# A change to a kernel

A Trainium2 kernel in raw Bass. Each change is traced through the code before it is run; then its result is given, and at the end why.

## The inputs

From the reference program:

~~~python
kernel_name = 'mk_hybrid_d1_jaxref_r4_e9aa7d'
~~~

The reference program's inputs, by name, type and shape:

~~~text
L0_attn_a_x: float32 [8, 512, 256]
L0_attn_a_w_qkv: float32 [256, 3072]
L0_attn_a_w_conv: float32 [16, 1, 13, 1]
L0_attn_a_w_fc: float32 [1024, 256]
L0_attn_a_b_fc: float32 [256]
L0_attn_b_Wq: float32 [256, 256]
L0_attn_b_Wk: float32 [256, 256]
L0_attn_b_Wv: float32 [256, 256]
L0_attn_b_Wo: float32 [256, 256]
L0_ffn_v_first: float32 [4, 512, 256]
L0_ffn_capital_shares: float32 [3]
L0_ffn_ln1_w: float32 [256]
L0_ffn_ln1_b: float32 [256]
L0_ffn_ln2_w: float32 [256]
L0_ffn_ln2_b: float32 [256]
L0_ffn_Wr: float32 [256, 256]
L0_ffn_Wv: float32 [256, 256]
L0_ffn_Wo: float32 [256, 256]
L0_ffn_Ws: float32 [256, 256]
L0_ffn_K_rwkv: float32 [2, 256, 1024]
L0_ffn_V_rwkv: float32 [2, 1024, 256]
L0_ffn_conf_rwkv: float32 [2, 256]
L0_ffn_W1: float32 [256, 256]
L0_ffn_W2: float32 [256, 256]
L0_ffn_W3: float32 [256, 256]
L0_ffn_conf_trans: float32 [256]
L0_ffn_w_diff: float32 [256]
L0_ffn_W_aff: float32 [256, 3]
L0_ffn_W_bridge: float32 [256, 256]
~~~

## The kernel

This version passes the check below. Parts that the changes do not touch are left out, as marked.

~~~python
from contextlib import ExitStack
import concourse.bass as bass
import numpy as np
from concourse import mybir
from concourse.alu_op_type import AluOpType as ALU
F32 = mybir.dt.float32
F32R = mybir.dt.float32r
BF16 = mybir.dt.bfloat16
ACT = mybir.ActivationFunctionType
AX_X = mybir.AxisListType.X
MAX_ALL = bass.bass_isa.ReduceOp.max
P = 128
B, T, C = 8, 512, 256
# ... lines 14 to 17 left out
HA, DA, M = 16, 64, 64
LG = T // M
NP = HA // 2
# ... lines 21 to 25 left out
HB, DB = 16, 16
QUAD = 4
EXPERTS = 3
# ... lines 29 to 35 left out
        self.data = [ctx.enter_context(nc.psum_tensor(f"bank{b}", [P, T], F32)) for b in range(8)]
# ... lines 37 to 42 left out
        self.before = list(banks.used)
# ... lines 44 to 49 left out
    def data(self, *name):
        return self.banks.data[self.place[name][0]]
    def filled(self, *name):
        return self.banks.bank_full[self.place[name][0]]
    def released(self, *name):
        return self.banks.bank_free[self.place[name][0]]
    def full(self, it, *name):
        b, k = self.place[name]
        return self.banks.bank_full[b], self.before[b] + it * self.each[b] + k + 1
    def read(self, it, *name):
        b, k = self.place[name]
        return self.banks.bank_free[b], self.before[b] + it * self.each[b] + k + 2
# ... lines 62 to 71 left out
class Core:
    def __init__(self, nc, ctx):
# ... lines 74 to 80 left out
        self.last, self.signals = None, Signals(nc)
        self.waits_met = {
            e: ctx.enter_context(nc.semaphore(f"waits_met_{e}")) for e in ("pe", "act", "dve", "pool", "sp")
# ... lines 84 to 87 left out
        self.last, self.signals = self.signals, Signals(self.nc)
# ... lines 89 to 96 left out
def sbuf(nc, ctx, name, shape, dtype=F32):
    return ctx.enter_context(nc.sbuf_tensor(name, shape, dtype))
WAYS = 4
BANDS_DVE, BANDS_EARLY = 2, 3
LAG_T = 3
def landmarks(core, la, dram):
    nc, banks, x = core.nc, core.banks, core.x
    with ExitStack() as ctx:
        sem = core.signals.sem
        wqk = sbuf(nc, ctx, "wqk", [P, CT, 2 * INNER])
        stats = sbuf(nc, ctx, "lm_stats", [P, WAYS, TT, 6])
        mv = sbuf(nc, ctx, "lm_mv", [P, WAYS, TT, 2])
        rstd = sbuf(nc, ctx, "lm_rstd", [P, WAYS, TT])
        xn = sbuf(nc, ctx, "lm_xn", [P, WAYS, TT, C])
# ... lines 111 to 125 left out
        stats_done, mv_done, var_done, rstd_done, xn_done = map(
            sem, ("lm_stats_done", "lm_mv_done", "lm_var_done", "lm_rstd_done", "lm_xn_done"))
        max_done, exp_done, sum_done, rcp_done, a_done, sums_done = map(
# ... lines 129 to 138 left out
        with nc.Block() as block:
# ... lines 140 to 209 left out
            def _(dve):
# ... lines 211 to 242 left out
                spread = lambda ap: ap.unsqueeze(2).to_broadcast([P, NP, M])
# ... lines 244 to 272 left out
            def _(pe):
                pe.wait_ge(core.ident_loaded, 16)
                with pe.Fori(0, B // WAYS) as it:
                    for par in range(WAYS):
                        pe.wait_ge(xn_done, it * WAYS * TT + (par + 1) * TT)
                        for ct in range(CT):
                            pe.wait_ge(*turn.free(it, "xT", par, ct))
# ... lines 280 to 284 left out
                            last.then_inc(turn.filled("xT", par, ct), 1)
                for par in range(WAYS):
                    for ct in range(CT):
                        pe.wait_ge(*turn.read(B // WAYS - 1, "xT", par, ct))
# ... lines 289 to 318 left out
class AttentionA:
    def __init__(self, nc, ctx, signals):
# ... lines 321 to 329 left out
        self.loaded = signals.sem("weights_a_loaded")
        self.loads = 0
    def load(self, eng, dram):
        rows = lambda ap: ap.rearrange("(j p) c -> p j c", p=P)
        for dst, src in (
                (self.wqT, rows(dram["wqT"])), (self.wkT, rows(dram["wkT"])), (self.wfc, rows(dram["w_fc"])),
                (self.bias, dram["b_fc"].partition_broadcast(P))):
            eng.dma_start(dst[:], src).then_inc(self.loaded, 16)
# ... lines 338 to 362 left out
def layer_a(core, la, dram):
    nc, banks, x = core.nc, core.banks, core.x
    HH = NP // 2
    PASSES = ((0, 0), (0, 1), (1, 0))
    with ExitStack() as ctx:
        sem = core.signals.sem
        buf = lambda name, shape: sbuf(nc, ctx, name, shape)
        stats, mv, rstd = buf("a_stats", [P, TT, 6]), buf("a_mv", [P, TT, 2]), buf("a_rstd", [P, TT])
        xn = buf("a_xn", [P, TT, C])
# ... lines 372 to 422 left out
        spread = lambda ap, n: ap.unsqueeze(2).to_broadcast([P, n, M])
# ... lines 424 to 432 left out
        with nc.Block() as block:
# ... lines 434 to 462 left out
            def _(dve):
                def statistics(n):
                    dve.wait_ge(s["xn_done"], n * TT)
                    core.met(dve, "dve")
                    for t in range(TT):
                        nc.vector.bn_stats(stats[:, t, :], cols(x, n * XB + t * C, C)).then_inc(s["stats_done"], 1)
                    for t in range(TT):
                        dve.wait_ge(s["stats_done"], n * TT + t + 1)
                        core.met(dve, "dve")
                        nc.vector.bn_aggr(mv[:, t, :], stats[:, t, :]).then_inc(s["mv_done"], 1)
                def normalise(n):
                    dve.wait_ge(s["rstd_done"], n + 1)
                    core.met(dve, "dve")
                    for t in range(TT):
                        nc.vector.tensor_scalar(xn[:, t, :], cols(x, n * XB + t * C, C), mv[:, t, 0:1], rstd[:, t:t + 1],
                                                ALU.subtract, ALU.mult).then_inc(s["xn_done"], 1)
                def second_part(it, *name):
                    hi, lo = parts_of[name]
                    dve.wait_ge(s["hi_done"], it * len(parts_of) + part_at[name] + 1)
# ... lines 482 to 600 left out
            def _(pool):
                def inverse_deviation(n):
                    pool.wait_ge(s["mv_done"], (n + 1) * TT)
                    core.met(pool, "pool")
                    nc.gpsimd.tensor_scalar(rstd[:], mv[:, :, 1], EPS, None, ALU.add).then_inc(s["var_done"], 1)
                    pool.wait_ge(s["var_done"], n + 1)
                    nc.gpsimd.tensor_tensor(rstd[:], rstd[:], core.neg_half[:], ALU.pow).then_inc(s["rstd_done"], 1)
                def batch(it, last, mark):
                    if not last:
                        inverse_deviation(it + 1)
                    pool.wait_ge(s["xn_done"], it * TT + TT)
# ... lines 612 to 616 left out
                    for f in range(2 * TT):
# ... lines 618 to 620 left out
                        nc.gpsimd.tensor_tensor(probs, probs, spread(rcp1[:, f], NP), ALU.mult).then_inc(s["probs1_done"], 1)
# ... lines 622 to 628 left out
            def _(act):
                def copy(it, dst, name):
                    act.wait_ge(*fills.full(it, *name))
                    nc.scalar.activation(dst, fills.data(*name)[:], ACT.Copy).then_inc(fills.released(*name), 1)
                def first_part(it, *name):
                    act.wait_ge(*fills.full(it, *name))
                    nc.scalar.activation(parts_of[name][0], fills.data(*name)[:], ACT.Copy).then_inc(s["hi_done"], 1)
# ... lines 636 to 644 left out
                def step(fl, it, i):
                    name = INVERSE_STEPS[i]
                    for g in range(GROUPS):
# ... lines 648 to 650 left out
                        if name[0] == "wz" and name[1] == ITERS - 1:
                            nc.scalar.activation(group(inverse, g), double(fl, *name, g)[:, :, 1, :], ACT.Copy).then_inc(
                                fl.released(*name, g), 1)
                        elif name == ("wz", RESTORE):
                            nc.scalar.activation(z[:, g], double(fl, *name, g)[:, :, 0, :], ACT.Copy)
                            nc.scalar.activation(wz[:, g, :, 1, :], double(fl, *name, g)[:, :, 1, :], ACT.Copy).then_inc(
# ... lines 657 to 707 left out
                nc.scalar.activation(wv[0][:].rearrange("p k n -> p (k n)"), wv_raw, ACT.Copy).then_inc(s["wv_hi"], 1)
                rounds(act, batch, step)
            @block.tensor
            def _(pe):
# ... lines 712 to 811 left out
                def batch(it, last, mark):
                    mark(0)
                    pe.wait_ge(s["xn_done"], it * TT + TT)
                    for k in range(CT):
# ... lines 816 to 818 left out
                        last.then_inc(fills.filled("xT", k), 1)
                    pe.wait_ge(s["landmarks_loaded"], it * 64 + 64)
                    for name, weight, diag in (("u", la.wqT, kl_diag), ("g", la.wkT, ql_diag)):
                        for k in range(4):
                            data = begin(it, name, k)
                            for j in range(HH):
                                pair = k % 2 * HH + j
# ... lines 826 to 831 left out
                    for k in range(CT):
                        pe.wait_ge(*fills.read(it, "xT", k))
# ... lines 834 to 897 left out
ROW = C + 2
# ... lines 899 to 914 left out
        self.rows = dram("rows", (POSITIONS, ROW))
# ... lines 916 to 934 left out
def router(core, ff, moe, ctx, dram, x_out):
    nc, banks, x = core.nc, core.banks, core.x
    run, prepares = ff.run, ff.run == 0
    buf = lambda name, shape, dtype=F32: sbuf(nc, ctx, f"{name}_{run}", shape, dtype)
# ... lines 939 to 943 left out
    stats, mv, stats2, mv2 = buf("f_stats", [P, TT, 6]), buf("f_mv", [P, 2, TT, 2]), buf("f_stats2", [P, TT, 6]), buf("f_mv2", [P, TT, 2])
    var1, part, part2, var2, rstd2, var3, rstd3 = (
        buf(n, [P, TT]) for n in ("f_var1", "f_part", "f_part2", "f_var2", "f_rstd2", "f_var3", "f_rstd3"))
    rstd, both = buf("f_rstd", [P, 2, TT]), buf("f_both", [P, 2, TT])
    nm, nmr = buf("f_nm", [P, TT]), buf("f_nmr", [P, 2, TT])
    xn, xq, x1 = (buf(n, [P, TT, C]) for n in ("f_xn", "f_xq", "f_x1"))
    hq = buf("f_hq", [P, 2, TT, ROW])
    xT, hT, gT, tT = (split(n, [P, CT, T]) for n in ("f_xT", "f_hT", "f_gT", "f_tT"))
# ... lines 952 to 1014 left out
    for j in range(B + 1):
        m = j - 1
        pair = lambda name, n: [(name, n, k) for k in range(2)]
# ... lines 1018 to 1029 left out
    fl = Fills(banks, [(name, n % 8) for n, name in enumerate(order)])
    full, free, read = (lambda *n: fl.full(0, *n)), (lambda *n: fl.free(0, *n)), (lambda *n: fl.read(0, *n))
    with nc.Block() as block:
        @block.sync
        def _(sp):
# ... lines 1035 to 1082 left out
            for i in range(TILES):
                sp.dma_start(moe.rows[i * T:(i + 1) * T, :].rearrange("(t p) c -> p t c", p=P), empty).then_inc(rows_cleared, 16)
# ... lines 1085 to 1122 left out
        def _(dve):
            def ready(*waits):
                for wait in waits:
                    dve.wait_ge(*wait)
# ... lines 1127 to 1129 left out
            def statistics(n):
# ... lines 1131 to 1134 left out
                for t in range(TT):
                    nc.vector.bn_stats(stats[:, t, :], cols(x, n * XB + t * C, C)).then_inc(s["stats_done"], 1)
                for t in range(TT):
                    ready((s["stats_done"], n * TT + t + 1))
                    nc.vector.bn_aggr(mv[:, n % 2, t, :], stats[:, t, :]).then_inc(s["mv_done"], 1)
# ... lines 1140 to 1161 left out
            def route(n):
# ... lines 1163 to 1171 left out
                spread = lambda ap: ap.unsqueeze(2).to_broadcast([P, TT, EXPERTS])
# ... lines 1173 to 1193 left out
            def place(n):
# ... lines 1195 to 1200 left out
                dve.sem_inc(fl.released("rank", n), 1)
            def add_third(n):
                ready((s["x1_added"], n * 2 + 2))
                for t in range(TT):
# ... lines 1205 to 1209 left out
                    if t % 2 == 1:
                        ready((s["x_steps"], n * TT + t + 1))
                        dve.sem_inc(fl.released(*bank), 1)
            ready((consts_loaded, CONSTS))
            for dst, src, value in ((tri, raw_tri, 0.0), (ones, raw_tri, 1.0)):
# ... lines 1215 to 1218 left out
                done.then_inc(s["consts_done"], 1)
            nc.vector.memset(earlier[:], 0.0).then_inc(s["consts_done"], 1)
# ... lines 1221 to 1297 left out
            def ready(*waits):
                for wait in waits:
                    pool.wait_ge(*wait)
# ... lines 1301 to 1363 left out
        def _(act):
            def first_part(name, dst, done):
                act.wait_ge(*full(*name))
                nc.scalar.activation(dst, fl.data(*name)[:], ACT.Copy).then_inc(s[done], 1)
            def gated(name, dst, bias_name, done):
                for k in range(CT):
# ... lines 1370 to 1373 left out
                    act.sem_inc(s[done], 1)
            def prepare(j):
                for part_name in PREPARED.get(j, []):
# ... lines 1377 to 1382 left out
                    nc.scalar.activation(hi, src, ACT.Copy, scale=scale).then_inc(s["w_hi_done"], 1)
# ... lines 1384 to 1395 left out
            def centre(n):
# ... lines 1397 to 1400 left out
                for t in range(TT):
                    nc.scalar.activation(xn[:, t, :], cols(x, n * XB + t * C, C), ACT.Identity, bias=nmr[:, n % 2, t:t + 1],
                                         scale=rstd[:, n % 2, t:t + 1]).then_inc(s["xn_done"], 1)
            for j in range(B + 1):
                m = j - 1
                if j < B:
# ... lines 1407 to 1409 left out
                    for k in range(CT):
                        act.wait_ge(*read("v", j, k))
                        nc.scalar.activation(gT[0][:, k], g[:, k], ACT.Copy).then_inc(s["g_hi"], 1)
# ... lines 1413 to 1415 left out
                if prepares:
                    if j == 0:
                        act.wait_ge(*full("product"))
                        nc.scalar.activation(product[:].rearrange("p k n -> p (k n)"), fl.data("product")[:], ACT.Copy).then_inc(
# ... lines 1420 to 1429 left out
                if m >= 0:
                    act.wait_ge(*full("route", m))
                    nc.scalar.activation(logitsT[0:8, :], fl.data("route", m)[0:8, :], ACT.Copy).then_inc(fl.released("route", m), 1)
                    for k in range(CT):
                        act.wait_ge(*read("u", m, k))
                        nc.scalar.activation(tT[0][:, k], gt[:, k], ACT.Copy).then_inc(s["t_hi"], 1)
# ... lines 1436 to 1440 left out
                if prepares and j in (2, 3):
                    act.wait_ge(*full("kb", j - 2))
                    nc.scalar.activation(ff.k_bias[j - 2][:], fl.data("kb", j - 2)[:, 0:HT], ACT.Copy).then_inc(fl.released("kb", j - 2), 1)
                    act.wait_ge(*read("kb", j - 2))
                    act.sem_inc(s["k_ready"], 1)
        @block.tensor
        def _(pe):
# ... lines 1448 to 1486 left out
            if prepares:
# ... lines 1488 to 1492 left out
                pe.sem_inc(fl.filled("early"), 1)
            for j in range(B + 1):
                m = j - 1
                if j < B:
                    for k in range(CT):
                        pe.wait_ge(*read("xT", j, k))
# ... lines 1499 to 1560 left out
                if m >= 0:
                    pe.wait_ge(s["counted"], m * 3 + 1)
                    data = begin("rank", m)
                    if m == 0:
                        pe.wait_ge(s["consts_done"], 3)
# ... lines 1566 to 1572 left out
                if prepares and j in (2, 3):
# ... lines 1574 to 1578 left out
                    pe.sem_inc(fl.filled("kb", e), 1)
# ... lines 1580 to 1582 left out
def experts(core, ff, moe, ctx, x_out):
    nc, banks = core.nc, core.banks
    run = ff.run
    buf = lambda name, shape, dtype=F32: sbuf(nc, ctx, f"{name}_{run}", shape, dtype)
    split = lambda name, shape: [buf(f"{name}_{part}", shape, F32R) for part in ("hi", "lo")]
    sem = lambda name: core.signals.sem(f"{name}_{run}")
    rows, hT = buf("e_rows", [P, 2, TT, ROW]), split("e_hT", [P, 2, CT, T])
# ... lines 1590 to 1593 left out
    rows_loaded = [sem(f"rows_loaded{p}") for p in range(2)]
# ... lines 1595 to 1607 left out
    fl = Fills(banks, order)
    full, free, read = (lambda *n: fl.full(0, *n)), (lambda *n: fl.free(0, *n)), (lambda *n: fl.read(0, *n))
    with nc.Block() as block:
        @block.sync
        def _(sp):
            def load_rows(i):
# ... lines 1614 to 1617 left out
                sp.dma_start(rows[:, i % 2], moe.rows[at:at + T, :].rearrange("(t p) c -> p t c", p=P)).then_inc(rows_loaded[i % 2], 16)
# ... lines 1619 to 1628 left out
            for p in range(2):
                sp.wait_ge(rows_loaded[p], 16 * ((TILES + 1 - p) // 2))
                sp.wait_ge(k_loaded[p], 32 * ((TILES - 1 - p) // 2))
        @block.vector
        def _(dve):
            def ready(*waits):
                for wait in waits:
                    dve.wait_ge(*wait)
            def take(i):
# ... lines 1638 to 1640 left out
                nc.vector.tensor_copy(token[:, i % 3], rows[:, i % 2, :, ID_COL]).then_inc(s["taken"], 1)
                nc.vector.tensor_copy(scale[:, i % 3], rows[:, i % 2, :, COEF_COL]).then_inc(s["taken"], 1)
# ... lines 1643 to 1647 left out
            def deliver(i):
# ... lines 1649 to 1651 left out
                for t in range(TT):
# ... lines 1653 to 1655 left out
                    if t % 2:
                        ready((s["y_done"], i * TT + t + 1))
                        dve.sem_inc(fl.released("e", i, t // 2), 1)
# ... lines 1659 to 1687 left out
        def _(act):
            def turned_hi(i):
                for k in range(CT):
                    act.wait_ge(*full("hT", i, k))
                    nc.scalar.activation(hT[0][:, i % 2, k], fl.data("hT", i, k)[:], ACT.Copy).then_inc(s["hT_hi"], 1)
# ... lines 1693 to 1709 left out
        def _(pe):
# ... lines 1711 to 1714 left out
            def turn(i):
                pe.wait_ge(rows_loaded[i % 2], 16 * (i // 2 + 1))
# ... lines 1717 to 1762 left out
NQUADS = HB // QUAD
PAIRS_B = HB // 2
PAIRS_H = PAIRS_B // 2
HEADS_H = HB // 2
PAIRS_ALL = B * PAIRS_B
Q_PARTS, K_PARTS_B = (0, 0, 1, 1, 0, 2), (0, 1, 0, 1, 2, 0)
STACK = len(Q_PARTS) * DB
# ... lines 1770 to 1777 stand in the diff
def layer_b(core, moe, dram):
    nc, banks, x = core.nc, core.banks, core.x
    with ExitStack() as ctx:
        sem = core.signals.sem
        buf = lambda name, shape, dtype=F32: sbuf(nc, ctx, name, shape, dtype)
        wq, wk, wv, wo = (buf(n, [P, CT, C]) for n in ("wq_b", "wk_b", "wv_b", "wo_b"))
        cos, sin = buf("cos", [P, T]), buf("sin", [P, T])
        raw_masks = buf("b_raw_masks", [P, 4 * P])
        ident16, masks = buf("ident16", [P, P], BF16), buf("masks16", [P, 2, 2 * P], BF16)
        stats, mv, var1, rstd = buf("b_stats", [P, TT, 6]), buf("b_mv", [P, TT, 2]), buf("b_var", [P, TT]), buf("b_rstd", [P, TT])
        xn, xnT = buf("b_xn", [P, TT, C]), buf("b_xnT", [P, CT, T])
        rotated, swapped = buf("b_rotated", [P, 2, T]), buf("b_swapped", [P, 2, T])
        parts = [buf(f"b_part{c}", [P, 2, T], BF16) for c in range(3)]
# ... lines 1791 to 1811 stand in the diff
        def steps_at(slot, offsets):
            return [(n, i) for i, offset in enumerate(offsets) for n in [batch_at(slot, offset)] if n is not None]
        scored = lambda slot: slot + LEAD if 0 <= slot + LEAD < PAIRS_ALL else None
        turned_at = lambda slot: slot if 0 <= slot < PAIRS_ALL else None
        def pv_at(slot):
            quad, later = divmod(slot - 2, 2)
            return (quad, ((0, 1), (2, 3))[later]) if 0 <= quad < B * NQUADS else (None, ())
# ... lines 1819 to 1821 left out
        def misc_early(slot):
            fills = [("xT", n, k) for n in [batch_at(slot, FRONT["xT"])] if n is not None for k in range(CT)]
            fills += [("qk", n, i) for n, i in steps_at(slot, FRONT["qk"])]
            fills = [("v", n, k) for n, k in steps_at(slot, FRONT["v"])] + fills
            return fills + [("max", n, f) for n, f in steps_at(slot, FRONT["max"])]
        def misc_late(slot):
            fills = [("o", o_at(slot))] if o_at(slot) is not None else []
            fills += [("attT", n, k) for n in [batch_at(slot, BACK["att"])] if n is not None for k in range(CT)]
            return fills + [("out", n, k) for n, k in steps_at(slot, BACK["out"])]
        order, used = [], {"st": 0, "s": 0, "pv": 0, "misc": 0}
        def add(kind, name):
            homes = {"st": (0, 1, 2), "s": (3, 4), "pv": (5,), "misc": (6, 7)}[kind]
            order.append((name, homes[used[kind] % len(homes)]))
            used[kind] += 1
        for slot in range(FIRST_SLOT, SLOTS):
            for u in range(len(UNITS)):
                if turned_at(slot) is not None:
                    add("st", ("st", slot, u))
# ... lines 1840 to 1849 left out
        fl = Fills(banks, order)
        full, free, read = (lambda *n: fl.full(0, *n)), (lambda *n: fl.free(0, *n)), (lambda *n: fl.read(0, *n))
        half_of = lambda pair: pair // PAIRS_H
        last_unit = len(UNITS) - 1
        with nc.Block() as block:
            @block.sync
            def _(sp):
# ... lines 1857 to 1859 left out
                def spread(n, step):
                    f, side = divmod(step, 2)
                    half, at = n * 2 + f, n * 4 + step
                    b = half % STACK_BUFS
                    sp.wait_ge(s["lo_done"], at + 1)
                    for c in range(3):
                        sp.dma_start(parts_out[at, c], parts[c][:, at % 2]).then_inc(s["parts_stored"], 16)
                    if half >= STACK_BUFS and side == 0:
                        sp.wait_ge(*full("st", (half - STACK_BUFS + 1) * PAIRS_H - 1, last_unit))
                    sp.wait_ge(s["parts_stored"], (at + 1) * 48)
# ... lines 1870 to 1883 stand in the diff
                    sp.dma_start(dst[:], dram[name].rearrange("(k p) n -> p k n", p=P)).then_inc(s["loaded"], 16)
                for dst, name in ((cos, "cos"), (sin, "sin"), (raw_masks, "masks")):
# ... lines 1886 to 1896 stand in the diff
                for b in range(STACK_BUFS):
                    sp.wait_ge(stack_loaded[b], B * 2 // STACK_BUFS * 2 * len(Q_PARTS) * 16)
                    sp.wait_ge(max_loaded[b], B * 2 // STACK_BUFS * 16)
            @block.vector
            def _(dve):
                def ready(*waits):
                    for wait in waits:
                        dve.wait_ge(*wait)
                def statistics(n):
                    ready((x_back[n], 16), (s["xn_done"], n * TT), (s["rstd_done"], n))
                    for t in range(TT):
                        nc.vector.bn_stats(stats[:, t, :], cols(x, n * XB + t * C, C)).then_inc(s["stats_done"], 1)
                    for t in range(TT):
                        ready((s["stats_done"], n * TT + t + 1))
                        nc.vector.bn_aggr(mv[:, t, :], stats[:, t, :]).then_inc(s["mv_done"], 1)
                def normalise(n):
                    ready((s["rstd_done"], n + 1))
                    if n:
                        ready(full("xT", n - 1, CT - 1))
                    for t in range(TT):
                        nc.vector.tensor_scalar(xn[:, t, :], cols(x, n * XB + t * C, C), mv[:, t, 0:1], rstd[:, t:t + 1],
                                                ALU.subtract, ALU.mult).then_inc(s["xn_done"], 1)
                def swap(n, step):
                    at = n * 4 + step
                    ready(full("qk", n, step))
                    if at >= 2:
                        ready((s["lo_done"], at - 1))
                    nc.vector.tensor_tensor(rotated[:, at % 2], fl.data("qk", n, step)[:], cos[:], ALU.mult)
                    nc.vector.stream_shuffle(swapped[:, at % 2], fl.data("qk", n, step)[:], [i ^ 1 for i in range(32)]).then_inc(
                        fl.released("qk", n, step), 1)
                def maximum(pair, u):
                    half = half_of(pair)
                    if u == 0 and pair % PAIRS_H == 0 and half >= 2:
# ... lines 1930 to 1949 stand in the diff
                    if q == 0 and n:
                        ready(full("attT", n - 1, CT - 1))
                    if quad:
                        ready((s["att_done"], quad))
                    o = fl.data("o", quad)[:].rearrange("p (t h d) -> p t h d", t=TT, h=QUAD)
                    nc.vector.reciprocal(rcp[:], o[:, :, :, DB]).then_inc(s["rcp_done"], 1)
                    ready((s["rcp_done"], quad + 1))
                    nc.vector.tensor_tensor(
                        att[:, :, q * QUAD * DB:(q + 1) * QUAD * DB].rearrange("p t (h d) -> p t h d", h=QUAD),
                        o[:, :, :, 0:DB], rcp[:].unsqueeze(3).to_broadcast([P, TT, QUAD, DB]), ALU.mult).then_inc(s["att_done"], 1)
                    ready((s["att_done"], quad + 1))
# ... lines 1961 to 1972 stand in the diff
                    for u in range(len(UNITS)):
                        if scored(slot) is not None:
                            maximum(scored(slot), u)
                        if u == 2:
                            for n, step in steps_at(slot, FRONT["qk"]):
                                if n + step == 0:
                                    ready((s["loaded"], LOADS))
                                swap(n, step)
                    if batch_at(slot, FRONT["xn"]) is not None:
                        normalise(batch_at(slot, FRONT["xn"]))
                    if o_at(slot) is not None:
                        divide(o_at(slot))
                    for n, k in steps_at(slot, BACK["out"]):
# ... lines 1986 to 1989 left out
            def _(pool):
                g = nc.gpsimd
                def ready(*waits):
                    for wait in waits:
                        pool.wait_ge(*wait)
                def deviation(n):
                    ready((s["mv_done"], (n + 1) * TT), (s["xn_done"], n * TT))
                    g.tensor_scalar(var1[:], mv[:, :, 1], EPS, None, ALU.add).then_inc(s["var_done"], 1)
                    ready((s["var_done"], n + 1))
                    g.tensor_tensor(rstd[:], var1[:], core.neg_half[:], ALU.pow).then_inc(s["rstd_done"], 1)
                def rotate(n, step):
                    at = n * 4 + step
                    ready(read("qk", n, step))
                    g.tensor_tensor(swapped[:, at % 2], swapped[:, at % 2], sin[:], ALU.mult).then_inc(s["turn_done"], 1)
                    ready((s["turn_done"], at + 1))
                    g.tensor_tensor(rotated[:, at % 2], rotated[:, at % 2], swapped[:, at % 2], ALU.add).then_inc(s["rot_done"], 1)
                def split_rest(n, step):
                    at = n * 4 + step
                    ready((s["hi_done"], at + 1))
                    g.tensor_tensor(rotated[:, at % 2], rotated[:, at % 2], parts[0][:, at % 2], ALU.subtract).then_inc(s["rest_done"], 1)
                    ready((s["mid_done"], at + 1))
                    g.tensor_tensor(parts[2][:, at % 2], rotated[:, at % 2], parts[1][:, at % 2], ALU.subtract).then_inc(s["lo_done"], 1)
                def split_max(n, f):
                    half = n * 2 + f
                    src, out = neg_max[:, half % 2], lambda c: max_parts[:, half % 2, :, c, :]
                    step = 0
                    def after(instruction):
                        nonlocal step
# ... lines 2018 to 2024 stand in the diff
                    after(g.tensor_tensor(rest[:], src, out(0), ALU.subtract))
# ... lines 2026 to 2041 stand in the diff
                    act.wait_ge(*full(*name))
                    return nc.scalar.activation(dst, fl.data(*name)[:, 0:size], ACT.Copy).then_inc(fl.released(*name), 1)
                def exponentials(pair, u):
                    ring = pair % PROBS_RING
                    if pair >= PROBS_RING:
                        act.wait_ge(*full("pv", (pair - PROBS_RING) // 2))
                    act.wait_ge(*full("st", pair, u))
                    nc.scalar.activation(probsT[:, ring, u], fl.data("st", pair, u)[:], ACT.Exp, scale=DB ** -0.5).then_inc(
                        fl.released("st", pair, u), 1)
                def high(n, step):
                    at = n * 4 + step
                    act.wait_ge(s["rot_done"], at + 1)
                    if at >= 2:
                        act.wait_ge(s["parts_stored"], (at - 1) * 48)
                    nc.scalar.activation(parts[0][:, at % 2], rotated[:, at % 2], ACT.Copy).then_inc(s["hi_done"], 1)
                def middle(n, step):
                    at = n * 4 + step
                    act.wait_ge(s["rest_done"], at + 1)
                    nc.scalar.activation(parts[1][:, at % 2], rotated[:, at % 2], ACT.Copy).then_inc(s["mid_done"], 1)
                def take(name):
                    kind, n = name[0], name[1]
                    if kind == "xT":
# ... lines 2064 to 2066 left out
                    if kind == "v":
                        k = name[2]
                        act.wait_ge(*full(*name))
                        if n >= 2:
                            act.wait_ge(*full("pv", (n - 1) * NQUADS - 1))
                        for t in range(2):
                            done = nc.scalar.activation(v[:, n % 2, 2 * k + t, :, 0:DB],
                                                        fl.data(*name)[:, t * C:(t + 1) * C].rearrange("p (h d) -> p h d", d=DB), ACT.Copy)
                        done.then_inc(fl.released(*name), 1)
                    if kind == "max":
                        half = n * 2 + name[2]
# ... lines 2078 to 2091 stand in the diff
                for slot in range(FIRST_SLOT, SLOTS):
# ... lines 2093 to 2098 stand in the diff
                        if u == 2:
                            for name in misc_early(slot):
                                take(name)
                        if u == 3:
                            for n, step in steps_at(slot - 1, FRONT["qk"]):
                                middle(n, step)
                    quad, tiles = pv_at(slot)
                    if 3 in tiles:
# ... lines 2107 to 2112 left out
            def _(pe):
# ... lines 2114 to 2116 left out
                def scores(pair, u, turned):
                    name = ("st" if turned else "s", pair, u)
                    b, head = half_of(pair) % STACK_BUFS, pair % PAIRS_H * 2
                    rows = slice(0, STACK + MAX_PARTS) if turned else slice(0, STACK)
                    data = begin(*name)
                    mask = masks[:, int(turned)]
                    if u == last_unit:
# ... lines 2124 to 2142 left out
                def misc(name):
                    kind, n = name[0], name[1]
                    if kind == "xT":
                        pe.wait_ge(s["xn_done"], (n + 1) * TT)
                    if kind == "attT":
                        pe.wait_ge(s["att_done"], (n + 1) * NQUADS)
                    if kind in ("qk", "v"):
                        for k in range(CT):
                            pe.wait_ge(*read("xT", n, k))
# ... lines 2152 to 2156 left out
                    if kind == "max":
                        pe.wait_ge(s["max_split"], (n * 2 + name[2] + 1) * SPLITS)
# ... lines 2159 to 2182 left out
                def products(quad, tiles):
                    n, q = divmod(quad, NQUADS)
                    if 0 in tiles:
                        for k in range(CT):
                            pe.wait_ge(*read("v", n, k))
                        pe.wait_ge(*read("st", quad * 2 + 1, last_unit))
                        begin("pv", quad)
                    data = fl.data("pv", quad)
                    for kt in tiles:
                        size = T - kt * P
                        for i in range(QUAD):
                            pair, e = quad * 2 + i // 2, i % 2
                            u, at = {0: (2 * e, 0), 1: (2 * e + 1, P), 2: (4, 2 * P * e), 3: (2 * e + 1, 0)}[kt]
                            last = nc.tensor.matmul(data[i * 32:(i + 1) * 32, kt * P:], v[:, n % 2, kt, q * QUAD + i, :],
                                                    probsT[:, pair % PROBS_RING, u, at:at + size], start=kt == 0, stop=kt == TT - 1,
                                                    skip_group_check=True)
                    if TT - 1 in tiles:
                        last.then_inc(fl.filled("pv", quad), 1)
                pe.wait_ge(s["loaded"], LOADS)
                pe.wait_ge(s["consts_done"], CONSTS)
                for slot in range(FIRST_SLOT, SLOTS):
                    for u in range(len(UNITS)):
                        if turned_at(slot) is not None:
                            if u == 0 and slot % PAIRS_H == 0:
                                half = half_of(slot)
# ... lines 2208 to 2214 stand in the diff
                            if u == 0 and pair % PAIRS_H == 0:
                                half = half_of(pair)
                                pe.wait_ge(stack_loaded[half % STACK_BUFS], 2 * len(Q_PARTS) * 16 * (half // STACK_BUFS + 1))
                            scores(pair, u, False)
                        if u == 1:
                            for name in misc_early(slot):
                                misc(name)
                        if u == 2 and pv_at(slot)[0] is not None:
# ... lines 2223 to 2287 left out
~~~

## The check

Each version is built for the chip and then run in the instruction-level simulator with its race detector on. The run must end, and the outputs must be finite and agree with the reference within bounds. A version can fail by a data race, a semaphore race, a deadlock, NaN or inf, wrong values, a read of memory that it has not written, or a refusal by the build. The simulator fills memory that was never written with NaN and refuses most reads of bytes that still belong to an earlier tile.

## Change 1, to the kernel above

~~~diff
--- before.py
+++ after.py
@@ -1770,8 +1770,8 @@
 MAX_PARTS = 3
 STACK_BUFS = 4
 PROBS_RING = 4
-LEAD = 6
-FRONT = {"stats": -14, "xn": -13, "xT": -12, "qk": (-11, -10, -8, -7), "v": (-6, -5), "max": (-2, 2)}
+LEAD = 7
+FRONT = {"stats": -15, "xn": -14, "xT": -13, "qk": (-12, -11, -8, -7), "v": (-6, -5), "max": (-2, 2)}
 BACK = {"att": 11, "out": (12, 15)}
 FIRST_SLOT, SLOTS = FRONT["stats"], PAIRS_ALL + PAIRS_B + 1
 UNITS = (((0, 3, 0),), ((0, 2, P), (0, 0, 0)), ((1, 3, 0),), ((1, 2, P), (1, 0, 0)), ((0, 1, 0), (1, 1, 2 * P)))
@@ -1791,21 +1791,22 @@
         stacked = [[buf(f"b_{side}_stacked{b}", [P, HEADS_H, T], BF16) for b in range(STACK_BUFS)] for side in ("q", "k")]
         neg_max, rest = buf("b_neg_max", [P, 2, TT, HEADS_H]), buf("b_max_rest", [P, TT, HEADS_H])
         max_parts, max_rows = buf("b_max_parts", [P, 2, TT, MAX_PARTS, HEADS_H], BF16), buf("b_max_rows", [P, 2, T], BF16)
+        one_rows = buf("b_one_rows", [P, T], BF16)
         v = buf("b_v", [P, 2, TT, HB, 2 * DB])
         probsT = buf("b_probsT", [P, PROBS_RING, len(UNITS), T])
         oT = buf("b_oT", [P, T])
         rcp, att, attT = buf("b_rcp", [P, TT, QUAD]), buf("b_att", [P, TT, C]), buf("b_attT", [P, CT, T])
         scratch = lambda name, shape: nc.dram_tensor(f"scratch_{name}", shape, BF16, kind="Internal").ap()
-        parts_out, max_out = scratch("b_parts", (B * 4, 3, P, T)), scratch("b_max", (B * 2, MAX_PARTS * HEADS_H, T))
-        names = ("loaded", "consts_done", "ones_done", "rows_done", "stats_done", "mv_done", "var_done", "rstd_done", "xn_done", "turn_done", "rot_done",
-                 "hi_done", "rest_done", "mid_done", "lo_done", "parts_stored", "reduced", "max_split", "max_copied", "max_stored", "rcp_done",
+        parts_out, max_out = scratch("b_parts", (B * 4, 3, P, T)), scratch("b_max", (B * 2 + 1, MAX_PARTS * HEADS_H, T))
+        names = ("loaded", "consts_done", "ones_done", "rows_done", "rows_stored", "rows_loaded", "stats_done", "mv_done", "var_done", "rstd_done", "xn_done", "turn_done", "rot_done",
+                 "hi_done", "rest_done", "mid_done", "lo_done", "parts_stored", "max_split", "max_stored", "rcp_done",
                  "att_done")
         s = {n: sem("b_" + n) for n in names}
         x_back = [sem(f"b_x_back{n}") for n in range(B)]
         stack_loaded = [sem(f"b_stack_loaded{b}") for b in range(STACK_BUFS)]
         max_loaded = [sem(f"b_max_loaded{b}") for b in range(STACK_BUFS)]
         LOADS, CONSTS, ONES = 7 * 16, 2, 2
-        REDUCES, SPLITS = 7 * PAIRS_H, 5
+        SPLITS, ROWS = 5, slice(0, MAX_PARTS * HEADS_H)
         def batch_at(slot, offset):
             n, rem = divmod(slot - offset, PAIRS_B)
             return n if rem == 0 and 0 <= n < B else None
@@ -1870,14 +1871,6 @@
                     for row, c in enumerate((Q_PARTS, K_PARTS_B)[side]):
                         sp.dma_start(stacked[side][b][row * DB:(row + 1) * DB, :, :],
                                      parts_out[at, c].rearrange("(h d) t -> d h t", d=DB)).then_inc(stack_loaded[b], 16)
-                def spread_max(n, f):
-                    half = n * 2 + f
-                    b = half % STACK_BUFS
-                    sp.wait_ge(s["max_copied"], half + 1)
-                    sp.dma_start(max_out[half], max_rows[0:MAX_PARTS * HEADS_H, half % 2]).then_inc(s["max_stored"], 16)
-                    sp.wait_ge(s["max_stored"], 16 * (half + 1))
-                    sp.dma_start(stacked[0][b][STACK:STACK + MAX_PARTS, :, :],
-                                 max_out[half].rearrange("(c h) t -> c h t", h=HEADS_H)).then_inc(max_loaded[b], 16)
                 load_x(0)
                 core.clear_last(sp)
                 for dst, name in ((wq, "WqT"), (wk, "WkT"), (wv, "WvT"), (wo, "WoT")):
@@ -1886,11 +1879,18 @@
                     sp.dma_start(dst[:], dram[name]).then_inc(s["loaded"], 16)
                 for n in range(1, B):
                     load_x(n)
-                for slot in range(FIRST_SLOT, SLOTS):
-                    for n, step in steps_at(slot, FRONT["qk"]):
-                        spread(n, step)
-                    for n, f in steps_at(slot, FRONT["max"]):
-                        spread_max(n, f)
+                spread(0, 0)
+                spread(0, 1)
+                sp.wait_ge(s["rows_done"], 1)
+                sp.dma_start(max_out[B * 2], one_rows[ROWS, :]).then_inc(s["rows_stored"], 16)
+                sp.wait_ge(s["rows_stored"], 16)
+                for b in range(STACK_BUFS):
+                    sp.dma_start(stacked[1][b][STACK:STACK + MAX_PARTS, :, :],
+                                 max_out[B * 2].rearrange("(c h) t -> c h t", h=HEADS_H)).then_inc(s["rows_loaded"], 16)
+                for n in range(B):
+                    for step in range(4):
+                        if n or step >= 2:
+                            spread(n, step)
                 sp.wait_ge(s["loaded"], LOADS)
                 for n in range(B):
                     sp.wait_ge(x_back[n], 16)
@@ -1930,20 +1930,14 @@
                         ready((s["max_split"], (half - 1) * SPLITS))
                     ready(full("s", pair, u))
                     data, head = fl.data("s", pair, u), pair % PAIRS_H * 2
-                    last = None
                     if u == last_unit:
                         last = nc.vector.tensor_reduce(neg_max[:, half % 2, 1, head:head + 2], data[:].rearrange("p (h n) -> p h n", h=2), AX_X,
                                                        ALU.max, negate=True)
-                        last.then_inc(s["reduced"], 1)
                     else:
                         for e, t, at in UNITS[u]:
-                            if last is not None:
-                                last.then_inc(s["reduced"], 1)
                             last = nc.vector.tensor_reduce(neg_max[:, half % 2, t, head + e:head + e + 1], data[:, at:at + (t + 1) * P], AX_X,
                                                            ALU.max, negate=True)
-                        last.then_inc(s["reduced"], 1)
-                    ready((s["reduced"], pair * 7 + (1, 3, 4, 6, 7)[u]))
-                    dve.sem_inc(fl.released("s", pair, u), 1)
+                    last.then_inc(fl.released("s", pair, u), 1)
                 def divide(quad):
                     n, q = divmod(quad, NQUADS)
                     ready(full("o", quad))
@@ -1961,12 +1955,11 @@
                     dve.sem_inc(fl.released("o", quad), 1)
                 def fill_ones():
                     nc.vector.memset(v[:, :, :, :, DB:], 0.0).then_inc(s["ones_done"], 1)
-                    for b in range(STACK_BUFS):
-                        nc.vector.memset(stacked[1][b][STACK:STACK + MAX_PARTS, :, :], 1.0).then_inc(s["rows_done"], 1)
+                    nc.vector.memset(one_rows[:], 1.0).then_inc(s["rows_done"], 1)
                     ready((s["ones_done"], 1))
                     nc.vector.memset(v[:, :, :, :, DB:DB + 1], 1.0).then_inc(s["ones_done"], 1)
                 for slot in range(FIRST_SLOT, SLOTS):
-                    if slot == FRONT["qk"][0] + 1:
+                    if slot == FRONT["qk"][1] + 1:
                         fill_ones()
                     if batch_at(slot, FRONT["stats"]) is not None:
                         statistics(batch_at(slot, FRONT["stats"]))
@@ -2018,7 +2011,8 @@
                         step += 1
                         instruction.then_inc(s["max_split"], 1)
                         ready((s["max_split"], half * SPLITS + step))
-                    ready((s["reduced"], (half + 1) * REDUCES))
+                    for u in range(last_unit + 1):
+                        ready(read("s", (half + 1) * PAIRS_H - 1, u))
                     if half >= 2:
                         ready(full("max", *divmod(half - 2, 2)))
                     after(g.tensor_copy(out(0), src))
@@ -2026,16 +2020,17 @@
                     after(g.tensor_copy(out(1), rest[:]))
                     after(g.tensor_tensor(rest[:], rest[:], out(1), ALU.subtract))
                     after(g.tensor_copy(out(2), rest[:]))
-                ready((s["loaded"], LOADS))
                 for slot in range(FIRST_SLOT, SLOTS):
                     if batch_at(slot, FRONT["stats"]) is not None:
                         deviation(batch_at(slot, FRONT["stats"]))
-                    for n, f in steps_at(slot, FRONT["max"]):
-                        split_max(n, f)
                     for n, step in steps_at(slot - 1, FRONT["qk"]):
                         split_rest(n, step)
                     for n, step in steps_at(slot, FRONT["qk"]):
+                        if n + step == 0:
+                            ready((s["loaded"], LOADS))
                         rotate(n, step)
+                    for n, f in steps_at(slot + 1, FRONT["max"]):
+                        split_max(n, f)
             @block.scalar
             def _(act):
                 def copy(dst, name, size=T):
@@ -2078,14 +2073,21 @@
                         if half >= 2:
                             act.wait_ge(s["max_stored"], 16 * (half - 1))
                         act.wait_ge(*full(*name))
-                        rows = slice(0, MAX_PARTS * HEADS_H)
-                        nc.scalar.activation(max_rows[rows, half % 2], fl.data(*name)[rows, :], ACT.Copy).then_inc(fl.released(*name), 1)
+                        nc.scalar.activation(max_rows[ROWS, half % 2], fl.data(*name)[ROWS, :], ACT.Copy).then_inc(fl.released(*name), 1)
                         act.wait_ge(*read(*name))
-                        act.sem_inc(s["max_copied"], 1)
+                        act.dma_start(max_out[half], max_rows[ROWS, half % 2]).then_inc(s["max_stored"], 16)
                     if kind == "attT":
                         if n:
                             act.wait_ge(*full("out", n - 1, 1))
                         copy(attT[:, name[2]], name)
+                def return_max(n, f):
+                    half = n * 2 + f
+                    b = half % STACK_BUFS
+                    if half >= STACK_BUFS:
+                        act.wait_ge(*full("st", (half - STACK_BUFS + 1) * PAIRS_H - 1, last_unit))
+                    act.wait_ge(s["max_stored"], 16 * (half + 1))
+                    act.dma_start(stacked[0][b][STACK:STACK + MAX_PARTS, :, :],
+                                  max_out[half].rearrange("(c h) t -> c h t", h=HEADS_H)).then_inc(max_loaded[b], 16)
                 act.wait_ge(s["loaded"], LOADS)
                 for dst, src in ((ident16[:], core.ident), (masks[:].rearrange("p a n -> p (a n)"), raw_masks)):
                     nc.scalar.activation(dst, src[:], ACT.Copy).then_inc(s["consts_done"], 1)
@@ -2093,6 +2095,9 @@
                     for u in range(len(UNITS)):
                         if turned_at(slot) is not None:
                             exponentials(slot, u)
+                        if u == 0:
+                            for n, f in steps_at(slot - 1, FRONT["max"]):
+                                return_max(n, f)
                         if u == 1:
                             for n, step in steps_at(slot - 1, FRONT["qk"]):
                                 high(n, step)
@@ -2208,7 +2213,7 @@
                                 pe.wait_ge(max_loaded[half % STACK_BUFS], 16 * (half // STACK_BUFS + 1))
                                 if half == 0:
                                     pe.wait_ge(s["ones_done"], ONES)
-                                    pe.wait_ge(s["rows_done"], STACK_BUFS)
+                                    pe.wait_ge(s["rows_loaded"], STACK_BUFS * 16)
                             scores(slot, u, True)
                         pair = scored(slot)
                         if pair is not None:
~~~

### Trace

1. The hunks in order.
 - Constants: `LEAD` 6→7; `FRONT` stats, xn, xT and the first two qk offsets move one slot earlier.
 - Buffers: `one_rows` [128, 512] BF16 is new, `max_out` gets a 17th block, the semaphores `reduced` and `max_copied` go, and `rows_stored` and `rows_loaded` come.
 - sync: `spread_max` goes; the slot loop becomes a plain loop over batches, with the ones rows sent through DRAM after `spread(0, 1)`.
 - vector `maximum`: the last reduce of a unit increments `released("s")` itself, and the wait on `reduced` goes. `fill_ones` writes `one_rows` and moves.
 - gpsimd: `split_max` waits on `read("s", ...)`, moves one slot earlier and goes behind rotate; the `loaded` wait moves.
 - scalar: it issues the `max_out` store and, one slot later, `return_max`.
 - tensor: waits on `rows_loaded` ≥ 64.

2. Space. `one_rows` adds 512·2 = 1024 bytes per partition. The total cannot be formed, because the buffers held by `core` are left out; growth is small.

3. Ones rows. `ROWS` = slice(0, 3·8) = 24 rows. `max_out[16]` is [24, 512]; viewed `(c h) t -> c h t` it is [3, 8, 512], equal to `stacked[1][b][96:99, :, :]`, where STACK = 6·16 = 96. The memset of `one_rows` increments `rows_done` to 1, sync waits for 1, stores, waits for 16, then loads four times onto `rows_loaded`, 64 in all. Tensor waits for exactly 64. Partitions 96..98 of the k stack are written by nobody else: `spread` fills rows 0..95. Fp32 1.0 memset into BF16 is legal.

4. Could sync block on this? `spread(0,0)` waits `lo_done` ≥ 1 and `spread(0,1)` ≥ 2; these come from gpsimd `split_rest` at slots −11 and −10. `fill_ones` runs on vector at slot FRONT["qk"][1]+1 = −10, before statistics of that slot. `swap(0,1)` is at slot −11, so vector reaches `fill_ones` without needing sync beyond the x loads and the `loaded` DMAs. `load_x(n)` for all n is issued earlier. The `ones_done` memsets on `v` occur at slot −10; `take v` writes columns 0:DB, disjoint, at slot −6.

5. Does the k-stack ones write meet an earlier reader? The first turned read is slot 0, behind `rows_loaded`; score reads use 0:96. No conflict.

6. `spread` order. Steps 0..3 of batch n are issued in order at −12, −11, −8, −7 plus 8n. For half = 2n+f ≥ 4 and side 0, sync waits for full("st", (half−3)·4−1, 4). At half 4 this is pair 3. Stack b=0 last held half 0, pairs 0..3, so the turned reads are done; score reads of half 0 came earlier on tensor, in order. Spread(2,0) belongs to slot −12+16 = 4: pair 3 is turned in slot 3. Scores of half 4 start with pair 16 at slot 9. Half 5: step 2 at slot 8, needs pair 7 (slot 7), scored pair 20 at slot 13. Sync no longer handles max, so its waits cannot stall that path.

7. Scores with LEAD 7: pair 0 is scored at slot −7. It needs steps 0 and 1, rotated at −12 and −11, split at −11 and −10. Pair 4, half 1, is scored at −3, steps at −8 and −7. Same slack as before for half 1 minus one slot; only timing depends on that.

8. Max timing. Half 0 has pairs 0..3, scored at slots −7..−4. `split_max(0,0)` runs for `steps_at(slot + 1)`, slot −3; tensor's max turn for half 0 is in `misc_early(-2)`. Half 1: pairs 4..7 at −3..0; split at slot 1, max at slot 2. Return at scalar slot −1 and 3, unit 0. Turned use of half 0 at slot 0 and half 1 at slot 4. Scalar `return_max(0,1)` at slot 3, u=0, comes after `exponentials(3, 0)`, which needs only half 0. Half 1 is needed at tensor slot 4, u=0. Scalar's slot-3 work does not need half 1. No cycle.

9. `return_max` for half 4: n=2, f=0 at slot −2+16+1 = 15. It waits full("st", 3, 4): long past. That wait protects rows 96..98 of the q stack b=0, last read by pair 3. Half 4 is used by turned pair 16 at slot 16. Sound.

10. Does the store read landed data? `act.wait_ge(*read(*name))` precedes `act.dma_start(max_out[half], ...)`, and `read` is base+k+2, the count after the release by the ACTIVATE. Is it reached only by that release? The bank's release count rises once per fill, in order. `max_rows` slot half%2 is rewritten at half behind `max_stored` ≥ 16(half−1), that is, store of half−2 done, provided stores are one at a time. For half=2 the threshold is 16; store of half 1 might also be in flight.

11. Can a sum be met by mixed increments? Store 0 at slot −2, `return_max(0)` at slot −1 waits `max_stored` ≥ 16 before store 1 at slot 2. Return 1 at slot 3 waits 32, before store 2 at slot 6. So each store finishes before the next; `max_stored` is unambiguous. `max_loaded[b]`: return of half 0 and half 4 on one semaphore; half 4 is issued after full("st", 3, 4), which tensor produced after waiting max_loaded ≥ 16. Ordered.

12. `rows_loaded` has four DMAs in flight and one wait at the full 64. Fine. `parts_stored`, three DMAs per step, is waited at the full (at+1)·48 before the next step.

13. `maximum` without `reduced`. A unit with two reduces, such as unit 1, now increments only on the last, and on completion. Does the release cover the earlier reduce, both for PSUM reuse and for `neg_max` reads by gpsimd? The vector queue is strict FIFO, and the Trainium skill says the next DVE op does not start until the pipe empties, unless it is not held, though this is no data-visibility fence on one engine. The existing code rests on the same form: `tensor_tensor(rotated...)` without increment, followed by `stream_shuffle(...).then_inc(fl.released(...))`, after which gpsimd reads `rotated` behind `read("qk")`. In-order completion of one engine, behind a wait on the increment of its later compute instruction, is thus what its race detector accepts.

14. `split_max` waits read("s", (half+1)·4−1, u) for u=0..4: the last pair's five units. Earlier pairs' units precede in vector order. `s` fills alternate banks 3 and 4, five per pair; u=4 and u=3 cover both banks. Could the semaphore wait be satisfied by a later value? It is ≥, monotone. `neg_max[half%2]` is rewritten by vector at half+2, behind `max_split` ≥ (half−1)·5 with half the new one: half 2 waits 5, the splits of half 0. Only the first split reads `neg_max` directly plus the subtract, so covered.

15. Does vector's self-release lose a needed wait, such as tensor refilling the bank? `free` waits the release of the previous occupant; the increment attaches to the last reader. `neg_max` writes are disjoint columns.

16. Deadlock from gpsimd order: at slot 1, rotate and split_rest come first, then `split_max(0,1)`, needing scores of pair 7 at slot 0. At slot −3, `split_max(0,0)` needs pair 3, scored at −4. Rotations at slot −4 (batch 1 step 0) have their `high` at scalar slot −3. Scalar slot −2 takes max 0 at u=2, needing tensor max fill, needing split at gpsimd slot −3. Gpsimd at slot −3 before it does split_rest(1,0), needing `hi_done` from scalar slot −3, u=1, and middle u=3. Satisfied. Half 2's `full("max",0,0)` is long before.

17. Scalar in slot −1 waits `max_stored`; the store is on its own queue, independent. Vector `swap` waits `lo_done` ≥ at−1: step at=2 at slot −8 waits 1. at=1 needs none. Step at=4 at slot −4 waits 3: step 2, split at −7. Fine. `middle` and `high` for steps at −12 and −11 alternate slots as −11, −10 before.

18. Misc bank order. `misc_early`: `xT` at −13, qk at −12, −11, −8 and −7, v at −6, −5, max at −2, 2. Periodic by 8: xT at 3, 11; qk at 4, 5, 8(=0), 9(=1); v at 2, 3; max at 6, 2 mod 8. Slot 3 has v then xT. Take order follows misc_early on scalar; qk releases on vector at u=2. v(n,k) needs xT of the same n: −13 vs −6. But xnT is rewritten by xT(n+1) at −5 while v(n,1) is also at −5 and qk(n,3) at −7. The list puts v before xT, and tensor issues v first; scalar's xT copy lies in the omitted lines 2064–2066. Previously xT(n+1) was at −4, v at −5. The scalar guard there decides: tensor issues v(n,1), and the xT fill is later in tensor order, so full("xT") implies v(n,1) finished its reads, as matmuls complete in program order. Scalar's copy waits that through `copy`. Closed by `fills = [("v", n, k) ...] + fills`.

19. statistics, slot −15+8 = −7 for n=1, waits `xn_done` 4 and `rstd_done`; xn at −14. `normalise(1)` at −6 waits full("xT", 0, 1), slot −13. FIRST_SLOT becomes −15. Gpsimd deviation(0) at −15 no longer waits `loaded`, and reads `mv`, its own `var1` and `core.neg_half` only; rotate(0,0) waits before `sin`. The body of `core.clear_last(sp)` is in omitted lines; gpsimd still waits `mv_done`, behind `x_back`. If that call relied on the loaded wait, it does not show.

20. V ring: v(n) at −6+8n waits full("pv", 2n·… (n−1)·2... NQUADS=4, quad 4(n−1)−1). Unchanged.

21. Forecast: no fault was found. The riskiest access is gpsimd's read of `neg_max` after dropping `reduced`; `ready(read("s", (half + 1) * PAIRS_H - 1, u))` with in-order vector completion closes it. The `rows_loaded` path closes at `STACK_BUFS * 16`. A pass is expected.

Verdict before the run: it passes the check (chance of passing: 77 in 100).

### Result

The version deadlocked.

~~~text
DeadlockException: Deadlock detected!
simulate(): machine quiescent with 57 timeline(s) still parked — deadlock:
  core 0 I-11997: parked on SemWait { wait: SyncWait { sync_type: semaphore, id: 255, ant_name: Some("b_lo_done"), wait_mode: sem_ge_imm, wait_value: Some(9), wait_reg: None }, receive_overhead_ns: 0 }
  core 0 I-12515: parked on SemWait { wait: SyncWait { sync_type: semaphore, id: 103, ant_name: Some("bank_full3"), wait_mode: sem_ge_imm, wait_value: Some(162), wait_reg: None }, receive_overhead_ns: 7 }
  core 0 I-13746: parked on SemWait { wait: SyncWait { sync_type: semaphore, id: 114, ant_name: Some("bank_free6"), wait_mode: sem_ge_imm, wait_value: Some(206), wait_reg: None }, receive_overhead_ns: 35 }
[cut]
~~~

## Trying a fix

The message, cut after three waits, shows `b_lo_done` at 9, `bank_full3` at 162 and `bank_free6` at 206. The first is `spread(2, 0)`; the others are likely vector's `maximum(10, 2)` and gpsimd's `rotate(2, 0)`, starved by tensor. With xT at -13, slot 3 has three early fills: v(1, 1), xT(2, 0), xT(2, 1), over banks 6 and 7. Tensor issues them at u 1, and the third needs the first's release. Scalar takes v(1, 1) at u 2, behind `exponentials(3, 2)`, whose fill tensor issues only afterwards. Slot -5 escapes, having no turned scores. A repair must leave at most two early fills per turned slot. xT back at -12 would meet qk in slot 4. Moving v to (-7, -6) gives loads of two and keeps v before the next xT.

~~~diff
--- before.py
+++ after.py
@@ -1772,5 +1772,5 @@
 PROBS_RING = 4
 LEAD = 7
-FRONT = {"stats": -15, "xn": -14, "xT": -13, "qk": (-12, -11, -8, -7), "v": (-6, -5), "max": (-2, 2)}
+FRONT = {"stats": -15, "xn": -14, "xT": -13, "qk": (-12, -11, -8, -7), "v": (-7, -6), "max": (-2, 2)}
 BACK = {"att": 11, "out": (12, 15)}
 FIRST_SLOT, SLOTS = FRONT["stats"], PAIRS_ALL + PAIRS_B + 1
~~~

Modulo 8 the early fills become qk in 0, v and qk in 1, v and max in 2, two xT in 3, qk in 4 and 5, max in 6. The new risk is v(2, 0) in slot 9: scalar waits for pv 3, which tensor fills in slot 9 at u 2 without needing that take. Late fills and the xT guard stand in left-out lines, and the dropped `reduced` waits have not been tested that far; a pass is still likelier. Chance of passing: 77 in 100.

The patched version passed the check.

The pass confirms that three early fills in slot 3 closed the cycle, and bears out v(2, 0) in slot 9 and the dropped `reduced` waits in the simulator; the patched version was not run on a chip. Tensor's own parked wait is in the cut part of the message and the body of `begin` is in left-out lines, so its wait for a free bank is read from how `free` and `released` are used elsewhere. The patch cures the fault. It moves v one slot earlier and gives up no part of the change. The try's "must leave at most two early fills" is too strong: releasing `v(1,1)` before tensor's unit 2 could also serve.

## Why change 1 failed

The rule comes from the code: tensor may put a third fill into the two misc banks at `if u == 1` only if the first can be released without anything that tensor issues later. Scalar's release of v at `if u == 2` lacks that, being behind `exponentials(slot, u)`. Before the change `"xT": -12` kept xT in slot 4, away from `v(1,1)`. A chip would hang too: the Trainium skill, under Debugging Trainium Hangs, names unsatisfiable semaphore waits as a cause.

The trace in hindsight. Step 18 failed. It noted "Slot 3 has v then xT" but checked only the overwrite of `xnT`, closing on `fills = [("v", n, k) ...] + fills`. It never counted the fills of the slot against the two banks of `"misc": (6, 7)`, nor placed scalar's `take(name)` behind its exponentials.

Step 16 tested for deadlock mainly around slots -4 to 1, and step 8 declared "No cycle" in slot 3 after looking at `return_max` and `exponentials(3, 0)`. Neither set tensor's unit-1 misc fills against scalar's unit-2 exponentials.

Step 21's forecast of a pass rested on these steps and was false.

To carry over. When a slot schedule moves, count the fills that each slot now puts into a shared bank ring. For each fill that reuses a bank, check whether the engine that frees that bank must before that wait on something the filling engine issues only after that fill.
